# A change to a kernel

A Trainium2 kernel in raw Bass. Each change is traced through the code before it is run; then its result is given, and at the end why.

## The inputs

From the reference program:

~~~python
kernel_name = 'mk_adaln_d1_jaxref_r8_56bee1'
~~~

The reference program's inputs, by name, type and shape:

~~~text
L0_attn_x: float32 [1, 2048, 256]
L0_attn_q_w: float32 [256, 256]
L0_attn_k_w: float32 [256, 256]
L0_attn_v_w: float32 [256, 256]
L0_attn_g_w: float32 [256, 256]
L0_attn_out_w: float32 [256, 256]
L0_attn_fc1_w: float32 [256, 1024]
L0_attn_fc1_b: float32 [1024]
L0_attn_fc2_w: float32 [1024, 256]
L0_attn_fc2_b: float32 [256]
L0_attn_retn_norm_w: float32 [256]
L0_attn_final_norm_w: float32 [256]
L0_ffn_gate_w: float32 [16, 256]
L0_ffn_expert_gate_up: float32 [16, 352, 256]
L0_ffn_expert_down: float32 [16, 256, 176]
L0_ffn_shared_gate_up: float32 [1408, 256]
L0_ffn_shared_down: float32 [256, 704]
L0_ffn_shared_gate_vec: float32 [1, 256]
L0_c: float32 [1, 256]
L0_wmod: float32 [256, 1536]
~~~

## The kernel

This version passes the check below. Parts that the changes do not touch are left out, as marked.

~~~python
from contextlib import ExitStack
from dataclasses import dataclass
import numpy as np
import concourse.bass as bass
from concourse import mybir
F32 = mybir.dt.float32
F32R = mybir.dt.float32r
ALU = mybir.AluOpType
ACT = mybir.ActivationFunctionType
AX = mybir.AxisListType
P = 128
N = 2048
E = 256
KB = E // P
NT = N // P
H = 16
DH = E // H
PAIRS = H // 2
STRIP = 32
F = 1024
FB = F // P
NX = 16
NR = NX + 1
TOPK = 4
I = 176
IT = I - P
GU = 2 * I
SI = 704
SBLOCKS = 6
SFULL = SI // P
SREST = SI - SFULL * P
HROWS = P // 2
ETILES = N * TOPK // P + NX
EUSED = ETILES - 1
ROW = E + 4
SPARE = N * TOPK
REGION = N + P
EMPTY = NX * REGION
G = 512
NG = N // G
# ... lines 41 to 46 stand in the diff
    f32 = np.float32
    angle = (f32(1.0) / f32(10000.0) ** np.linspace(0.0, 1.0, DH // 2, dtype=f32)).astype(f32)
    phase = (np.arange(N, dtype=f32)[:, None] * angle[None, :]).astype(f32)
    cos = np.repeat(np.cos(phase), 2, axis=1).astype(f32)
# ... lines 51 to 59 left out
    same = (np.arange(P)[:, None] // DH == np.arange(H)[None, :] % (H // 2)).astype(f32)
# ... lines 61 to 80 left out
class Stage:
# ... lines 82 to 86 left out
    done: dict
    ahead: object = None
    rows: object = None
# ... lines 90 to 97 left out
def build(nc, io, out):
# ... lines 99 to 101 left out
    with ctx:
        scopes = [ctx]
        home = {}
        def sb(name, shape, dt=F32, side="left"):
            size = 4 * int(np.prod(shape[1:]))
            tensor = scopes[-1].enter_context(nc.sbuf_tensor(name, shape, dt, side=side))
            home[name] = nc.sbuf_base - size if side == "left" else nc.sbuf_top
            return tensor
        phase_sems = []
        def sem(name):
            phase_sems.append(nc.alloc_semaphore(name))
# ... lines 113 to 119 left out
        def wait(eng, s, value):
            if isinstance(value, int) and value <= 0:
                return
            eng.wait_ge(s, value)
        bank = [ctx.enter_context(nc.psum_tensor(f"bank{b}", [P, 512], F32)) for b in range(8)]
        ident = sb("ident", [P, P])
        neghalf, eps = sb("neghalf", [P, H]), sb("eps", [P, H])
        gb = sb("gb", [P, E])
        weights = sb("weights", [P, TOPK, NT])
# ... lines 129 to 135 stand in the diff
                scopes.append(attended)
                modb = sb("modb", [P, 6, E])
                h_all = sb("h_all", [P, NT, E])
                x2T = [sb(f"x2T_{n}", [P, KB, N], F32R) for n in ("hi", "lo")]
# ... lines 140 to 143 left out
                a1 = [sb(f"a1_{n}", [P, RING1, G], F32R) for n in ("hi", "lo")]
                near = mlp_buffers(sb)
                def at(name, shape, dt=F32):
                    offset = place[0]
                    place[0] = offset + 4 * int(np.prod(shape[1:])) + 31 & ~31
                    return nc.alloc_sbuf_tensor_at(name, shape, dt, offset=offset)
# ... lines 150 to 153 left out
                rows = sb("rows", [P, NT, ROW], side="right")
# ... lines 155 to 164 left out
                retention = attention(nc, io, at, sem, wait, alone, bank, ident, neghalf, eps, modb, gb, h_all, x2T, wf1, wf2, wmod, w2_32)
                forward = mlp(nc, io, sem, wait, alone, bank, ident, neghalf, modb, h_all, x2T, wf1, wf2, act1, a1, near, early, h3T,
                              rows, logits, order, chosen, before_tile, ebefore, wsg, dram, s_filled, retention.done)
# ... lines 168 to 191 left out
            place = [home["modb"]]
            def put(name, shape, dt=F32):
                home[name] = place[0] + 31 & ~31
                place[0] = home[name] + 4 * int(np.prod(shape[1:]))
                return nc.alloc_sbuf_tensor_at(name, shape, dt, offset=home[name])
            wgu = [put("wgu_hi", [P, KB, NX, GU], F32R)]
            assert place[0] >= home["x2T_hi"]
            last = forward.rows(NT - TPG)
            shared = shared_and_dispatch(nc, io, put, sem, wait, alone, bank, gb, weights, tile_expert, tile_row, h3T, rows, logits,
                                         order, chosen, before_tile, ebefore, wsg, wgu, dram, s_filled, s_down, home, last)
            assert place[0] <= home["b1"]
            wgu.append(put("wgu_lo", [P, KB, NX, GU], F32R))
            wgu.append(nc.alloc_sbuf_tensor_at("wgu_raw", [P, KB, NX, GU], F32, offset=home["wgu_lo"]))
            assert place[0] <= home["wsg_lo"]
            experts = experts_and_combine(nc, io, sem, wait, alone, bank, ident, gb, weights, tile_expert, tile_row, wgu, rows, dram,
                                          s_down, out, home, shared.done)
# ... lines 208 to 228 left out
def attention(nc, io, sb, sem, wait, alone, bank, ident, neghalf, eps, modb, gb, h_all, x2T, wf1, wf2, wmod, w2_32):
# ... lines 230 to 257 left out
    sg = sb("sg", [P, 2, E])
# ... lines 259 to 272 left out
    S = {n: sem("s_" + n) for n in names}
# ... lines 274 to 287 left out
    def sync(sp, mlp):
        def load_x(t, p):
            wait(sp, S["h1"], per(1, t - 2))
            sp.dma_start(xt[:, p, :], x_tiles[t, :, :]).then_inc(S[f"x_in{p}"], 16)
        def load_trig(t, p):
            wait(sp, S["rope"], per(3, t - 2))
            sp.dma_start(trig[:, p, :, :], io["t_trig"][t, :, :, :]).then_inc(S[f"trig_in{p}"], 16)
        sp.dma_start(ccol[:, :], io["L0_c"]).then_inc(S["vecs"], 16)
        sp.dma_start(rw[:, :], io["L0_attn_retn_norm_w"]).then_inc(S["vecs"], 16)
        mlp.ahead.load_spare()
        load_x(0, 0)
        for k in range(KB):
            sp.dma_start(wq32[:, k, :], io["qkvg"][k * P:k * P + P, :]).then_inc(S[f"wq_in{k}"], 16)
# ... lines 301 to 304 left out
        sp.dma_start(wo32[:, :, :], io["L0_attn_out_w"].rearrange("(k p) n -> p k n", p=P)).then_inc(S["wo_in"], 16)
        load_trig(1, 1)
        sp.dma_start(fw[:, :], io["L0_attn_final_norm_w"]).then_inc(S["fw_in"], 16)
        sp.wait_ge(S["h"], 1)
        sp.dma_start(w2_32, io["L0_attn_fc2_w"].rearrange("(k p) n -> p k n", p=P)).then_inc(S["w2_in"], 16)
        sp.dma_start(w1_32[:, :, :], io["L0_attn_fc1_w"].rearrange("(k p) n -> p k n", p=P)).then_inc(S["w1_in"], 16)
# ... lines 311 to 532 left out
    def vector(dve, mlp):
# ... lines 534 to 661 left out
        def body(t, p, live):
            q = 1 - p
            first = isinstance(t, int) and t == 0
# ... lines 665 to 723 left out
    def tensor(pe, mlp):
        def modulation(c):
            for k in range(KB):
                mm = nc.tensor.matmul(b_mod[c][:, :], scol[:, k:k + 1].broadcast_to([P, P]), wmod[:, k, 512 * c:512 * c + 512],
# ... lines 728 to 755 left out
        def project_out(t, p, behind=2):
            pe.wait_ge(S["yT_lo"], per(1, t))
            wait(pe, S["x2_lo"], per(1, t - behind))
            for k in range(KB):
                mm = product3(b_out[:, 0:E], [a[:, k, :] for a in yT], [w[:, k, :] for w in wo], k == 0, k == KB - 1)
            mm.then_inc(S["out_ps"], 1)
        def retain(t, p):
            pe.wait_ge(S["qT"], per(1, t))
            wait(pe, S["state"], per(1, t - 1))
            for g in range(4):
                mm = nc.tensor.matmul(b_o[:, g * P:g * P + P], state[:, 4 * g:4 * g + 4, :], qT[:, g // 2, :],
                                      start=(g == 0), stop=(g == 3), skip_group_check=True)
            mm.then_inc(S["inter"], 1)
        def scores(t, p):
# ... lines 770 to 773 left out
            for c in range(KB):
                for e in range(2):
                    for r in range(4):
                        dims = slice(STRIP * r, STRIP * r + STRIP)
                        col = (2 * c + e) * P
                        mm = nc.tensor.matmul(b_s[r][:, col:col + P], kT[e][dims, c, :], qT[dims, c, :], start=True, stop=True)
# ... lines 780 to 788 left out
        def project_qk(t, p):
            pe.wait_ge(S["hT_lo"], per(1, t))
            for k in range(KB):
                mm = product3(b_qk[:, :], [a[:, p, k, :] for a in hT], [w[:, k, 0:512] for w in wq], k == 0, k == KB - 1)
            mm.then_inc(S["qk_ps"], 1)
        def project_vg(t, p):
            wait(pe, S["m1"], per(1, t - 1))
            for k in range(KB):
                mm = product3(b_vg[:, :], [a[:, p, k, :] for a in hT], [w[:, k, 512:1024] for w in wq], k == 0, k == KB - 1)
            mm.then_inc(S["vg_ps"], 1)
        def attend(t, p):
            for pair in ((2, 1), (0, 3)):
                pe.wait_ge(S[f"m{pair[0]}"], per(1, t))
                pe.wait_ge(S[f"m{pair[1]}"], per(1, t))
                for c in range(KB):
                    for row in pair:
                        for e in range(2):
                            h = 8 * c + 2 * row + e
                            strip = STRIP * (h % 4)
                            mm = nc.tensor.matmul(b_o[strip:strip + STRIP, (h // 4) * P:(h // 4) * P + P], vpad[:, p, h, :],
# ... lines 809 to 815 left out
        def state_update(t, p):
            for a in range(2):
                mm = nc.tensor.matmul(b_st[:, a * 8 * (DH + 1):(a + 1) * 8 * (DH + 1)],
                                      qk[:, p, E + a * P:E + a * P + P], vpad[:, p, 8 * a:8 * a + 8, 0:DH + 1],
                                      start=(isinstance(t, int) and t == 0 and a == 0), stop=(isinstance(t, int) and t == NT - 1 and a == 1),
                                      skip_group_check=True)
# ... lines 822 to 890 left out
def mlp(nc, io, sem, wait, alone, bank, ident, neghalf, modb, h_all, x2T, wf1, wf2, act1, a1, near, early, h3T,
        rows, logits, order, chosen, before_tile, ebefore, wsg, dram, s_filled, before):
    b1, b2, wr, xt, res, (st6, mv, ve, rstd), xn, hT32, fill, spare = near
    RING = RING1
    h3 = early[:, 0:TPG * E].rearrange("p (t e) -> p t e", e=E)
    versus = early[:, TPG * E:(TPG + 2) * E].rearrange("p (t e x) -> p t e x", t=2, x=NX)
    STAGE = 10
    stage = rows[:, STAGE:NT, :].rearrange("p t c -> p (t c)")[:, 0:2 * KB * GU].rearrange("p (c k n) -> p c k n", c=2, k=KB)
# ... lines 899 to 901 left out
    S = {n: sem("m_" + n) for n in names}
# ... lines 903 to 905 left out
    outs = [[bank[3], bank[0]], [bank[1], bank[4]]]
    b_tr, b_lg = bank[2], bank[6]
    SKEW = 2
# ... lines 909 to 913 left out
    def chunk(n):
        cols = slice(n * GU, n * GU + GU)
        return stage[:, n % 2, :, :], [w[:, :, cols] for w in wsg]
# ... lines 917 to 1002 left out
    def scalar(act):
        for g in range(1, NG):
            for b in range(FB):
                gelu(g, b)
                if g == 1 and b < SCH:
                    st, dst = chunk(b)
# ... lines 1009 to 1012 left out
    def split(g, b):
        dve, n = nc.vector, g * FB + b
        dve.wait_ge(S["a_hi"], n + 1)
        nc.vector.tensor_tensor(a1[1][:, b % RING, :], act1[:, b % 2, :], a1[0][:, b % RING, :].bitcast(F32), ALU.subtract).then_inc(S["a_lo"], 1)
    ahead.split = lambda b: split(0, b)
    def vector(dve):
# ... lines 1019 to 1021 left out
        for g in range(1, NG):
            for b in range(FB):
                if g == 1 and 0 < b <= SCH:
                    st, dst = chunk(b - 1)
                    dve.wait_ge(S["w_hi"], b)
                    nc.vector.tensor_tensor(dst[1], st, dst[0].bitcast(F32), ALU.subtract).then_inc(S["w_lo"], 1)
# ... lines 1028 to 1051 left out
    def first_product(g, b):
# ... lines 1053 to 1059 left out
        for k in range(KB):
            m = slice(b * P, b * P + P)
            for i, (wn, xn_) in enumerate(((0, 0), (0, 1), (1, 0))):
                mm = nc.tensor.matmul(hidden[b % 2][:, :], wf1[wn][:, k, m], x2T[xn_][:, k, cols],
                                      start=(k == 0 and i == 0), stop=(k == KB - 1 and i == 2))
        mm.then_inc(S["f_ps"], 1)
    def second_product(g, b):
        pe, n = nc.tensor, g * FB + b
        pe.wait_ge(S["a_lo"], n + 1)
        if n == 0:
            pe.wait_ge(before["m3"], NT)
            pe.wait_ge(before["state"], NT)
        elif n == FB:
            pe.wait_ge(before["oT"], NT)
            pe.wait_ge(before["yT_lo"], NT)
        if b == 0:
            wait(pe, S["x3"], (g - 1) * TPG)
        for i in range(TPG):
            dst = outs[g % 2][i // 2][:, (i % 2) * E:(i % 2) * E + E]
            cols = slice(i * P, i * P + P)
            for j, (an, wn) in enumerate(((0, 0), (0, 1), (1, 0))):
                mm = nc.tensor.matmul(dst, a1[an][:, b % RING, cols], wf2[wn][:, b, :],
                                      start=(b == 0 and j == 0 and i % 2 == 0), stop=(b == FB - 1 and j == 2), skip_group_check=True)
        mm.then_inc(S["fc2"], 1)
    ahead.first_product, ahead.second_product = lambda b: first_product(0, b), lambda b: second_product(0, b)
    def tensor(pe):
        for g in range(1, NG):
            for b in range(FB):
# ... lines 1088 to 1094 left out
                if g == 1 and b == TAIL:
                    pe.wait_ge(before["x2_lo"], NT)
                    pe.wait_ge(before["x2"], NT)
# ... lines 1098 to 1105 left out
    def rows_from(first):
        return normalised_rows(nc, sem, wait, alone, neghalf, ident, modb, h_all, near, early, h3T, rows, logits, order, chosen, before_tile,
# ... lines 1108 to 1126 left out
def normalised_rows(nc, sem, wait, alone, neghalf, ident, modb, h_all, near, early, h3T, rows, logits, order, chosen, before_tile,
# ... lines 1128 to 1131 left out
    sp, pool, act, dve, pe = nc.sync, nc.gpsimd, nc.scalar, nc.vector, nc.tensor
    later = first > 0
    S = S if S else {n: sem("n_" + n) for n in ROW_STEPS}
# ... lines 1135 to 1138 left out
    def store(t, i):
# ... lines 1140 to 1142 left out
        sp.dma_start(rows[:, t, 0:E], h3[:, i, :]).then_inc(S[f"row_out{i}"], 16)
# ... lines 1144 to 1155 left out
    def add_residual(g, i):
        t = g * TPG + i
        if not later:
            dve.wait_ge(S["fc2"], per(FB, g))
            dve.wait_ge(S["res"], per(1, t))
        nc.vector.tensor_tensor(h_all[:, t, :], outs[g % 2][i // 2][:, (i % 2) * E:(i % 2) * E + E], res[:, i, :], ALU.add).then_inc(S["x3"], 1)
    def stats(g, i):
# ... lines 1163 to 1170 left out
        nc.vector.tensor_scalar(ve[:, p, :], mv[:, p, 1:2], EPS, None, ALU.add).then_inc(S["ve"], 1)
    def centre(g, i):
        t, p = g * TPG + i, i % 2
        wait(dve, S["h3"], upto(t - 2))
        nc.vector.scalar_tensor_tensor(xn[:, p, :], h_all[:, t, :], mv[:, p, 0:1], modb[:, 4, :], ALU.subtract, ALU.mult).then_inc(S["xn"], 1)
    def modulate(g, i):
# ... lines 1177 to 1180 left out
        wait(dve, S[f"row_out{i}"], (g - first // TPG) * 16)
        nc.vector.scalar_tensor_tensor(h3[:, i, :], xn[:, p, :], rstd[:, p, :], modb[:, 3, :], ALU.mult, ALU.add).then_inc(S["h3"], 1)
    def low_part(g, i):
        t, p = g * TPG + i, i % 2
        dve.wait_ge(S["hi"], upto(t))
        cols = slice(t * P, t * P + P)
        nc.vector.tensor_tensor(h3T[1][:, :, cols], hT32[:, p, :, :], h3T[0][:, :, cols].bitcast(F32), ALU.subtract).then_inc(S["lo"], 1)
# ... lines 1188 to 1191 left out
    def compare(g, h):
        t, u = g * TPG + 2 * h, g * 2 + h - pair0
        two = slice(t, t + 2)
        dve.wait_ge(S["lg"], t + 2 - kept)
        nc.vector.tensor_tensor(versus[:, :, :, :], logits[:, two, 0:NX].unsqueeze(2).broadcast_to([P, 2, NX, NX]),
                                logits[:, two, 0:NX].unsqueeze(3).broadcast_to([P, 2, NX, NX]), ALU.subtract).then_inc(S["versus"], 1)
        dve.wait_ge(S["versus"], u + 1)
        nc.vector.scalar_tensor_tensor(versus[:, :, :, :], ebefore[:, :, :].unsqueeze(1).broadcast_to([P, 2, NX, NX]), -TINY,
                                       versus[:, :, :, :], ALU.mult, ALU.is_lt).then_inc(S["ahead"], 1)
    def choose(g, h):
        t, u = g * TPG + 2 * h, g * 2 + h - pair0
        two = slice(t, t + 2)
        dve.wait_ge(S["ahead"], u + 1)
        nc.vector.tensor_reduce(order[:, two, :], versus[:, :, :, :], AX.X, ALU.add).then_inc(S["order"], 1)
# ... lines 1206 to 1208 left out
        for n in range(2):
            wait(dve, S["before"], 2 * u + n)
            nc.vector.tensor_tensor(before_tile[:, t + n + 1, :], before_tile[:, t + n, :], chosen[:, t + n, :], ALU.add).then_inc(S["before"], 1)
# ... lines 1212 to 1218 left out
    def route(g, i):
# ... lines 1220 to 1222 left out
        for k in range(KB):
            mm = nc.tensor.matmul(b_lg[:, 0:NR], hT32[:, p, k, :], wr[:, k, :], start=(k == 0), stop=(k == KB - 1))
        mm.then_inc(S["lg_ps"], 1)
    return Rows(S, store, inverse_std, evacuate, add_residual, stats, centre, modulate, low_part, keep_logits, compare, choose, transpose_h3, route)
def shared_and_dispatch(nc, io, sb, sem, wait, alone, bank, gb, weights, tile_expert, tile_row, h3T, rows, logits,
                        order, chosen, before_tile, ebefore, wsg, wgu, dram, s_filled, s_down, home, last):
    INT = mybir.dt.int32
    NB, LAST = SBLOCKS, SBLOCKS - 1
    bank = [bank[n] for n in (0, 3, 5, 7, 1, 4, 2, 6)]
    LG = NG - 1
    RING, SKEW = 3, 2
    wsd = [sb(f"wsd_{n}", [P, NB, E], F32R) for n in ("hi", "lo")]
    hid = sb("hid", [P, 2, G])
    a1 = [sb(f"s_a1_{n}", [P, RING, G], F32R) for n in ("hi", "lo")]
    stage = sb("stage", [P, 2, 2, E])
    wsd_raw = nc.alloc_sbuf_tensor_at("wsd_raw", [P, NB, E], F32, offset=home["wsd_lo"])
# ... lines 1239 to 1244 stand in the diff
    same_row = table[:, 2 * NX + ETILES:2 * NX + ETILES + NT * NX]
    region, steps, tile_no = table[:, 0:NX], table[:, NX:2 * NX], table[:, 2 * NX:2 * NX + ETILES]
    dest, unfilled = sb("dest", [P, TOPK, NT], INT), sb("unfilled", [P, NX], INT)
    best = sb("best", [P, NT])
    pick, slot = sb("pick", [P, NT, NX]), sb("slot", [P, TOPK, NT], INT)
    early_slots = nc.alloc_sbuf_tensor_at("early_slots", [P, EARLY, NX], F32, offset=home["fill"])
# ... lines 1251 to 1254 left out
    behind, needed = sb("behind", [NX, RESULT_QUEUES]), sb("needed", [NX, RESULT_QUEUES], INT)
    wsum, wrec = sb("wsum", [P, NT]), sb("wrec", [P, NT])
    names = """tab_in ones down_in0 down_in1 down_in2 gu_in0 gu_in1 gu_in2 gu_in3 wd_in0 wd_in1 wd_in2 wd_in3 w_hi wd_lo w_lo z_ps g_ps u_ps act hid a_hi a_lo fc2 x_in0 x_in1 x_in2 x_in3 sh x4 x4_out0 x4_out1 x4_out2 x4_out3
        chain ez exps rank_ps count_ps base_ps tiles_ps first slots pad col tiles free gain weighed""".split()
    S = {n: sem("r_" + n) for n in names}
    s_sent = [sem(f"r_sent{t}") for t in range(NT)]
    gate_b, up_b, b_rank, b_count = bank[0:2], bank[2:4], bank[6], bank[7]
    outs = [bank[4:6], bank[6:8]]
# ... lines 1263 to 1265 left out
    def groups(body):
        for g in range(NG):
            body(g, g % 2)
    def chunk(n):
        b = 2 * n
        return (io["shared_d"][b * P:(b + 2) * P, :].rearrange("(b p) n -> p b n", p=P),
                wsd_raw[:, b:b + 2, :], [w[:, b:b + 2, :] for w in wsd])
    DOWN = NCHUNKS + NX
    PAIRED = [(e // 2) * 2 + (e % 2) * NX // 2 for e in range(NX // 2)]
    def pieces(g, b):
# ... lines 1276 to 1278 left out
    def piece(n):
# ... lines 1280 to 1284 left out
        return (wda_raw[:, e:e + 2, :] if d < NX // 2 - 2 else stage[:, d % 2, :, :], [w[:, e:e + 2, :] for w in wda],
                S[f"wd_in{d // 2}"], 16 * 2)
    def sync(sp):
        def load_down(n):
            src, st, _ = chunk(n)
            sp.dma_start(st, src).then_inc(S[f"down_in{n}"], 16)
        experts_gu = io["expert_gu"].rearrange("(k p) e n -> e p k n", p=P)
        def load_piece(n):
            st, _, landed, _ = piece(n)
            src = experts_gu[n - NCHUNKS, :, :, :] if n < DOWN else io["expert_d"][0:P, PAIRED[n - DOWN]:PAIRED[n - DOWN] + 2, :]
            sp.dma_start(st, src).then_inc(landed, 16)
        def load_x3(g, i):
            wait(sp, S[f"x4_out{i}"], g * 16)
            sp.dma_start(x4[:, i, :], x3_tiles[g * TPG + i, :, :]).then_inc(S[f"x_in{i}"], 16)
        def store_x4(g, i):
            sp.wait_ge(S["x4"], g * TPG + i + 1)
            sp.dma_start(x4_tiles[g * TPG + i, :, :], x4[:, i, :]).then_inc(S[f"x4_out{i}"], 16)
        def fill_up(e):
            row = sp.value_load(first_free[0:1, e:e + 1], min_val=0, max_val=EMPTY)
            sp.dma_start(dram["dispatched"][bass.ds(row, P), 0:E], gb[:, :]).then_inc(s_filled, 16)
            with nc.allow_non_contiguous_dma(reason="one index per row"):
                sp.dma_start(dram["dispatched"][bass.ds(row, P), E:E + 1].bitcast(INT), unfilled[:, e:e + 1]).then_inc(s_filled, 16)
        def body(g, q):
            if g:
                sp.wait_ge(S["g_ps"], NB * g)
# ... lines 1310 to 1329 left out
        for dst, name in ((later, "t_later"), (table, "t_route"), (dest, "t_dest"), (unfilled, "t_unfilled")):
            sp.dma_start(dst[tuple([slice(None)] * len(dst.shape))], io[name]).then_inc(S["tab_in"], 16)
        for n in range(NCHUNKS):
            load_down(n)
        for i in range(TPG):
            last.store(NT - TPG + i, i)
        groups(body)
# ... lines 1337 to 1342 stand in the diff
            sp.dma_start(x4_tiles[NT - TPG + i, :, :], x4[:, i, :]).then_inc(S[f"x4_out{i}"], 16)
    def gpsimd(pool):
        nc.gpsimd.memset(rows[:, :, E:ROW], 0.0).then_inc(S["pad"], 1)
        nc.gpsimd.memset(ones[:, :], 1.0).then_inc(S["ones"], 1)
# ... lines 1347 to 1349 left out
        def low_down(n):
            _, st, dst = chunk(n)
            pool.wait_ge(S["w_hi"], n + 1)
            nc.gpsimd.tensor_tensor(dst[1], st, dst[0].bitcast(F32), ALU.subtract).then_inc(S["wd_lo"], 1)
        PACE = 4
        sent = [0]
        def number(k, tiles):
            for t in tiles:
                wait(pool, s_sent[t], 16 * k)
            cols = slice(tiles[0], tiles[-1] + 1)
            nc.gpsimd.tensor_copy(rows[:, cols, E:E + 1].bitcast(INT), dest[:, k, cols].unsqueeze(2)).then_inc(S["col"], 1)
        def send(k, tiles, numbered, ready):
            pool.wait_ge(S["col"], numbered)
            pool.wait_ge(S["slots"], ready)
            for t in tiles:
# ... lines 1365 to 1367 left out
                pool.indirect_dma_start(out=dram["dispatched"], out_offset=bass.IndirectOffsetOnAxis(ap=slot[:, k, t:t + 1], axis=0),
                                        in_=rows[:, t, :], in_offset=None).then_inc(s_sent[t], 16)
# ... lines 1370 to 1390 left out
        done = 2 * TOPK
        number(0, near2)
        number(0, far2)
        send(0, near2, done + 1, TOPK + 1)
        send(0, far2, done + 2, TOPK + 1)
        for k in range(1, TOPK):
            number(k, near2)
            send(k, near2, done + 2 * k + 1, TOPK + k + 1)
            number(k, far2)
            send(k, far2, done + 2 * k + 2, TOPK + k + 1)
        for t in range(NT):
            pool.wait_ge(s_sent[t], 16 * TOPK)
    def scalar(act):
        def split(st, dst, landed, count):
            act.wait_ge(landed, count)
            nc.scalar.copy(dst[0], st).then_inc(S["w_hi"], 1)
        def exponentials():
            act.wait_ge(S["ez"], 1)
            nc.scalar.activation(ez[:, :, :], ez[:, :, :], ACT.Exp).then_inc(S["exps"], 1)
            nc.scalar.activation(sgate[:, :], logits[:, :, NX], ACT.Exp, scale=-1.0).then_inc(S["exps"], 1)
        def high_down(n):
            _, st, dst = chunk(n)
            split(st, dst, S[f"down_in{n}"], 16)
        def silu(g, b):
            n, m = g * NB + b, P if b < LAST else HROWS
            act.wait_ge(S["g_ps"], n + 1)
            wait(act, S["a_lo"], n - 1)
            nc.scalar.activation(hid[P - m:P, b % 2, :], gate_b[b % 2][0:m, :], ACT.Silu).then_inc(S["act"], 1)
        def high(g, b):
            n, m = g * NB + b, P if b < LAST else HROWS
            act.wait_ge(S["hid"], n + 1)
            wait(act, S["fc2"], n - 2)
            nc.scalar.copy(a1[0][0:m, b % RING, :], hid[0:m, b % 2, :]).then_inc(S["a_hi"], 1)
# ... lines 1424 to 1436 left out
        def body(g, q):
            for b in range(3 if g == 0 else 0, NB):
                silu(g, b)
                high(g, b)
                if g == 0 and b == NB - 1:
                    exponentials()
                for n in pieces(g, b):
                    if n >= DOWN + NX // 2 - 2:
                        act.wait_ge(S["g_ps"], NB * NG)
                    split(*piece(n))
        groups(body)
    def vector(dve):
        def low(st, dst, n):
            dve.wait_ge(S["w_hi"], n + 1)
            nc.vector.tensor_tensor(dst[1], st, dst[0].bitcast(F32), ALU.subtract).then_inc(S["w_lo"], 1)
        done = [0]
        def chain(ins):
            done[0] += 1
            ins.then_inc(S["chain"], 1)
            dve.wait_ge(S["chain"], done[0])
# ... lines 1457 to 1462 left out
        def rank_early():
# ... lines 1464 to 1466 left out
            nc.vector.tensor_tensor(early_slots[:, :, :], ranked, region.unsqueeze(1).broadcast_to([P, EARLY, NX]), ALU.add).then_inc(S["first"], 1)
            dve.wait_ge(S["first"], 1)
# ... lines 1469 to 1480 left out
        def tiles_of_experts():
            dve.wait_ge(S["count_ps"], 1)
            nc.vector.tensor_tensor(first_free[:, :], b_count[0:1, NX:2 * NX], region[0:1, :], ALU.add).then_inc(S["free"], 1)
# ... lines 1484 to 1486 left out
            nc.vector.tensor_scalar(gain[:, 1:2], used[:, :], -float(P), float(REGION), ALU.mult, ALU.add).then_inc(S["gain"], 1)
        def ends_of_experts():
# ... lines 1489 to 1493 left out
            nc.vector.tensor_scalar(needed[:, :], behind[:, :], -16.0, 16.0 * (ETILES // RESULT_QUEUES), ALU.mult, ALU.add).then_inc(S["tiles"], 1)
        def experts_of_tiles():
            dve.wait_ge(S["tiles_ps"], 1)
            nc.vector.tensor_scalar(tile_expert[0:1, :], b_count[0:1, 0:ETILES], NX - 1.0, None, ALU.min).then_inc(S["tiles"], 1)
            nc.vector.scalar_tensor_tensor(tile_row[0:1, :], tile_no[0:1, :], float(P), b_count[0:1, ETILES:2 * ETILES], ALU.mult, ALU.add).then_inc(S["tiles"], 1)
        def less_best():
            chain(nc.vector.tensor_reduce(best[:, :], logits[:, :, 0:NX], AX.X, ALU.max))
            nc.vector.tensor_tensor(ez[:, :, :], logits[:, :, 0:NX], best[:, :].unsqueeze(2).broadcast_to([P, NT, NX]), ALU.subtract).then_inc(S["ez"], 1)
# ... lines 1502 to 1508 left out
        def share():
            chain(nc.vector.tensor_reduce(wsum[:, :], weights[:, :, :].rearrange("p k t -> p t k"), AX.X, ALU.add))
            chain(nc.vector.reciprocal(wrec[:, :], wsum[:, :]))
            nc.vector.tensor_tensor(weights[:, :, :], weights[:, :, :], wrec[:, :].unsqueeze(1).broadcast_to([P, TOPK, NT]), ALU.mult).then_inc(S["weighed"], 1)
        def product(g, b):
            n = g * NB + b
            dve.wait_ge(S["act"], n + 1)
            if b < LAST:
                dve.wait_ge(S["u_ps"], g * LAST + b + 1)
                nc.vector.tensor_tensor(hid[:, b % 2, :], hid[:, b % 2, :], up_b[b % 2][:, :], ALU.mult).then_inc(S["hid"], 1)
            else:
                nc.vector.tensor_tensor(hid[0:HROWS, b % 2, :], hid[HROWS:P, b % 2, :], gate_b[b % 2][HROWS:P, :], ALU.mult).then_inc(S["hid"], 1)
        def low_hidden(g, b):
            n = g * NB + b
            dve.wait_ge(S["a_hi"], n + 1)
            wait(dve, S["fc2"], n - 2)
            if b < LAST:
                nc.vector.tensor_tensor(a1[1][:, b % RING, :], hid[:, b % 2, :], a1[0][:, b % RING, :].bitcast(F32), ALU.subtract).then_inc(S["a_lo"], 1)
            else:
                nc.vector.tensor_tensor(a1[0][HROWS:P, b % RING, :], hid[0:HROWS, b % 2, :], a1[0][0:HROWS, b % RING, :].bitcast(F32),
                                        ALU.subtract).then_inc(S["a_lo"], 1)
        def add_shared(g, i, q):
            t, p = g * TPG + i, i % 2
            dve.wait_ge(S["fc2"], per(NB, g))
            wait(dve, S["x4"], per(1, t - 2))
            nc.vector.scalar_tensor_tensor(sh[:, p, :], outs[q][i // 2][:, (i % 2) * E:(i % 2) * E + E], sgate[:, bass.ds(t, 1)],
                                           gb[:, :], ALU.mult, ALU.mult).then_inc(S["sh"], 1)
            dve.wait_ge(S["sh"], per(1, t))
            dve.wait_ge(S[f"x_in{i}"], g * 16 + 16)
            nc.vector.tensor_tensor(x4[:, i, :], sh[:, p, :], x4[:, i, :], ALU.add).then_inc(S["x4"], 1)
# ... lines 1539 to 1599 left out
        def body(g, q):
            if g == 0:
                first_blocks()
            for b in range(3 if g == 0 else 0, NB):
                if b == SKEW and g > 0:
                    for i in range(TPG):
                        add_shared(g - 1, i, 1 - q)
                hidden(g, b)
                route(g, b)
                for n in pieces(g, b):
# ... lines 1610 to 1617 stand in the diff
            cols = slice(tiles[0], tiles[-1] + 1)
            nc.tensor.matmul(b_rank[:, 0:width], ones[:, :], before_tile[:, cols, :], start=True, stop=False)
            nc.tensor.matmul(b_rank[:, 0:width], later[:, :], chosen[:, cols, :], start=False, stop=True).then_inc(S["rank_ps"], 1)
        def early_ranks():
# ... lines 1622 to 1624 left out
        def count():
            pe.wait_ge(last.S["before"], 2 + TPG)
# ... lines 1627 to 1637 left out
        def first_product(g, b):
            n = g * NB + b
            cols = bass.ds(g * G, G)
            for part, dst, done in ((0, gate_b, "g_ps"), (SFULL * P, up_b, "u_ps")):
                if b == LAST and done == "u_ps":
                    continue
                start = part + b * P if b < LAST else 2 * SFULL * P
                wait(pe, S["act" if done == "g_ps" and b != 1 else "hid"], n - 1)
                for k in range(KB):
                    for i, (wn, xn_) in enumerate(((0, 0), (0, 1), (1, 0))):
                        mm = nc.tensor.matmul(dst[b % 2][:, :], wsg[wn][:, k, start:start + P], h3T[xn_][:, k, cols],
                                              start=(k == 0 and i == 0), stop=(k == KB - 1 and i == 2))
                mm.then_inc(S[done], 1)
        def second_product(g, b, q):
            n = g * NB + b
            if isinstance(g, int) and g == 0:
                pe.wait_ge(S["wd_lo"], b // 2 + 1)
            pe.wait_ge(S["a_lo"], n + 1)
            if g == 0 and b == 0:
                pe.wait_ge(last.S["x3"], TPG)
            if b == 0:
                wait(pe, S["sh"], (g - 1) * TPG)
                if isinstance(g, int) and g == 1:
# ... lines 1661 to 1667 stand in the diff
        first_product(0, 0)
        early_ranks()
        pe.wait_ge(S["first"], 1)
        last.transpose_h3(LG, 0)
# ... lines 1672 to 1674 left out
        second_product(0, 0, 0)
# ... lines 1676 to 1678 left out
        second_product(0, 1, 0)
# ... lines 1680 to 1683 left out
        second_product(0, 2, 0)
# ... lines 1685 to 1687 left out
        second_product(0, 3, 0)
        base_of_experts()
        def body(g, q):
            for b in range(NB if g else 0):
                first_product(g, b)
                if g == 1 and b == 0:
                    tiles_of_experts()
                if b >= SKEW:
                    second_product(g, b - SKEW, q)
# ... lines 1697 to 1705 stand in the diff
    bank = [bank[n] for n in (0, 3, 5, 7, 1, 4, 2, 6)]
    XR, YR = 16, RESULT_QUEUES
    TROWS = P // 2
    place = [0]
    def at(name, shape, dt=F32):
        offset = place[0] + 31 & ~31
        place[0] = offset + 4 * int(np.prod(shape[1:]))
        return nc.alloc_sbuf_tensor_at(name, shape, dt, offset=offset)
    wda = before["wda"]
    place[0] = home["wsg_lo"]
    xe = [at(f"xe{r}", [P, ROW]) for r in range(XR)]
# ... lines 1717 to 1722 stand in the diff
    hT = [at(f"e_hT_{n}", [P, 4, 2 * P], F32R) for n in ("hi", "lo")]
    yb = at("yb", [P, YR, E])
    names = "x4_in w_hi w_lo zero xT_ps x_hi x_lo gu_ps sg hx hT_ps h_hi h_lo y_ps y".split()
    S = {n: sem("e_" + n) for n in names}
    s_in = [sem(f"e_in{r}") for r in range(XR)]
    s_sent = [sem(f"e_sent{r}") for r in range(YR)]
    QUARTER = NT // 4
    s_ys = [[sem(f"c_ys{k}_{q}") for q in range(4)] for k in range(TOPK)]
    s_sum = [sem(f"c_sum{k}") for k in range(TOPK)]
    s_diag, s_used, s_mixed, s_last = sem("c_diag"), sem("c_used"), sem("c_mixed"), sem("c_last")
    SUMMED, MIXED = range(0, NT, 2), range(1, NT, 2)
    DIAGS = 8
    diag = nc.alloc_sbuf_tensor_at("diag", [P, DIAGS, P], F32, offset=home["s_x4"])
    s_out = sem("c_out")
    flat = [w[:, :, :, :].rearrange("p k e n -> p k (e n)").bitcast(F32) for w in wgu[0:2]]
    assert NT * E <= (NX - TOPK + 1) * GU
    ys = [flat[k // 2][:, k % 2, 0:NT * E].rearrange("p (t e) -> p t e", e=E) for k in range(TOPK)]
    acc = wda[1][:, :, :].bitcast(F32)
    res = dram["results"][0:N * TOPK, :].rearrange("(t p k) e -> k p t e", k=TOPK, p=P)
    out_tiles = out.rearrange("a (t p) e -> (a t) p e", p=P)
    t_bank, gu_bank, hT_bank, y_bank = bank[0:2], bank[2:4], bank[4:6], bank[6:8]
    mixed_bank = bank
    dispatched = dram["dispatched"]
# ... lines 1746 to 1752 stand in the diff
    def sent(j, r):
        return (j - r % YR) * (16 // YR) + 16
    def pipeline(eng, body):
# ... lines 1756 to 1763 left out
    def sync(sp):
        sp.wait_ge(before["g_ps"], SBLOCKS * NG)
        sp.wait_ge(before["tiles"], 3)
        def body(j, r, live):
            if live(0):
# ... lines 1769 to 1776 stand in the diff
                for i in range(TPG):
                    sp.wait_ge(before[f"x4_out{i}"], 16 * NG)
                sp.wait_ge(S["w_lo"], NCH)
                sp.dma_start(rows[:, :, 0:E], dram["x4_rows"].rearrange("(t p) e -> p t e", p=P)).then_inc(S["x4_in"], 16)
        pipeline(nc.sync, body)
        for k in range(TOPK):
            if k < TOPK - 1:
                e = NX - TOPK + k
                counts = [sp.value_load(before["needed"][e:e + 1, r:r + 1], min_val=16 * (N // P // YR), max_val=16 * (ETILES // YR)) for r in range(YR)]
# ... lines 1786 to 1788 left out
                sp.wait_ge(s_sent[r], counts[r])
            for q in range(4):
                tiles = slice(q * QUARTER, (q + 1) * QUARTER)
                sp.dma_start(ys[k][:, tiles, :], res[k, :, tiles, :]).then_inc(s_ys[k][q], 16)
# ... lines 1793 to 1798 stand in the diff
            pool.indirect_dma_start(out=dram["results"], out_offset=bass.IndirectOffsetOnAxis(ap=xe[r][:, E:E + 1].bitcast(INT), axis=0),
                                    in_=yb[:, r % YR, :], in_offset=None).then_inc(s_sent[r % YR], 16)
        def body(j, r, live):
            if live(LAG): send(j - LAG, (r - LAG) % XR)
        pipeline(nc.gpsimd, body)
        for r in range(YR):
# ... lines 1805 to 1813 stand in the diff
        def high_x(j, p):
            act.wait_ge(S["xT_ps"], per(1, j))
            wait(act, S["gu_ps"], per(1, j - 2))
            nc.scalar.copy(xT[0][:, p, :, :], t_bank[p][:, 0:E]).then_inc(S["x_hi"], 1)
        def silu(j, p):
            act.wait_ge(S["gu_ps"], per(1, j))
            wait(act, S["hx"], per(1, j - 2))
            nc.scalar.activation(sg[:, p, :], gu_bank[p][:, 0:I], ACT.Silu).then_inc(S["sg"], 1)
        def high_h(j, p, q):
            act.wait_ge(S["hT_ps"], per(1, j))
            wait(act, S["y_ps"], per(1, j - 4))
# ... lines 1825 to 1835 stand in the diff
            for n, t in enumerate(MIXED):
                c = k * len(MIXED) + n
                wait(act, s_used, c - DIAGS + 1)
                nc.scalar.activation(diag[:, c % DIAGS, :], ident[:, :], ACT.Identity, scale=weights[:, k, t:t + 1]).then_inc(s_diag, 1)
# ... lines 1840 to 1846 left out
    def vector(dve):
        def low_w(n):
            dve.wait_ge(S["w_hi"], n + 1)
            st, dst = chunk(n)
            nc.vector.tensor_tensor(dst[TROWS:P], st[TROWS:P], dst[TROWS:P].bitcast(F32), ALU.subtract).then_inc(S["w_lo"], 1)
        dve.wait_ge(S["zero"], 1)
        def low_x(j, p):
            dve.wait_ge(S["x_hi"], per(1, j))
            nc.vector.tensor_tensor(xT[1][:, p, :, :].rearrange("p k s -> p (k s)"), t_bank[p][:, 0:E],
                                    xT[0][:, p, :, :].bitcast(F32).rearrange("p k s -> p (k s)"), ALU.subtract).then_inc(S["x_lo"], 1)
        def product(j, p):
            dve.wait_ge(S["sg"], per(1, j))
            wait(dve, S["hT_ps"], per(1, j - 2))
            nc.vector.tensor_tensor(hx[:, p, 0:P], sg[:, p, 0:P], gu_bank[p][:, I:I + P], ALU.mult)
            twice = hx[:, p, P:2 * P].rearrange("p (n c) -> p n c", n=2)[:, :, 0:IT]
            nc.vector.tensor_tensor(twice, sg[:, p, P:I].unsqueeze(1).broadcast_to([P, 2, IT]),
                                    gu_bank[p][:, I + P:GU].unsqueeze(1).broadcast_to([P, 2, IT]), ALU.mult).then_inc(S["hx"], 1)
        def low_h(j, p, q):
            dve.wait_ge(S["h_hi"], per(1, j))
            nc.vector.tensor_tensor(hT[1][:, q, :], hT_bank[p][:, 0:2 * P], hT[0][:, q, :].bitcast(F32), ALU.subtract).then_inc(S["h_lo"], 1)
        def result(j, r):
            dve.wait_ge(S["y_ps"], per(1, j))
            wait(dve, s_sent[r % YR], sent(j - YR, r))
# ... lines 1870 to 1881 stand in the diff
            for n, t in enumerate(SUMMED):
                dve.wait_ge(s_ys[k][t // QUARTER], 16)
                if k:
                    dve.wait_ge(s_sum[k - 1], n + 1)
                nc.vector.scalar_tensor_tensor(acc[:, t, :], ys[k][:, t, :], weights[:, k, t:t + 1],
                                               acc[:, t, :] if k else rows[:, t, 0:E], ALU.mult, ALU.add).then_inc(s_sum[k], 1)
                if k == TOPK - 1:
                    dve.wait_ge(s_mixed, n + 1)
                    nc.vector.tensor_tensor(acc[:, t + 1, :], mixed_bank[n][:, 0:E], rows[:, t + 1, 0:E], ALU.add).then_inc(s_last, 1)
    def tensor(pe):
        pe.wait_ge(before["tiles"], 3)
        def transpose_x(j, r):
            if isinstance(j, int) and j < 2:
                pe.wait_ge(before["act"], SBLOCKS * NG - 1 + j)
                pe.wait_ge(before["hid"], SBLOCKS * NG - 1 + j)
            pe.wait_ge(s_in[r], (j - r) * (16 // XR) + 16)
            wait(pe, S["x_lo"], per(1, j - 2))
            for k in range(KB):
                tr = nc.tensor.transpose(t_bank[r % 2][:, k * P:k * P + P], xe[r][:, k * P:k * P + P], ident[:, :])
            tr.then_inc(S["xT_ps"], 1)
# ... lines 1902 to 1906 left out
        def gate_up(j, p, e):
            pe.wait_ge(S["x_lo"], per(1, j))
            wait(pe, S["hx"], per(1, j - 2))
            for k in range(KB):
                for i, (xn_, wn) in enumerate(((0, 0), (0, 1), (1, 0))):
                    mm = nc.tensor.matmul(gu_bank[p][:, 0:GU], xT[xn_][:, p, k, :], wgu[wn][:, k, e, :],
                                          start=(k == 0 and i == 0), stop=(k == KB - 1 and i == 2))
            mm.then_inc(S["gu_ps"], 1)
        def transpose_h(j, p):
            if isinstance(j, int) and j == 0:
                pe.wait_ge(before["sh"], NT - TPG)
            pe.wait_ge(S["hx"], per(1, j))
            wait(pe, S["h_lo"], per(1, j - 2))
            for k in range(2):
                tr = nc.tensor.transpose(hT_bank[p][:, k * P:k * P + P], hx[:, p, k * P:k * P + P], ident[:, :])
            tr.then_inc(S["hT_ps"], 1)
        def down(j, r, e):
            p = r % 2
            pe.wait_ge(S["h_lo"], per(1, j))
            wait(pe, S["y"], per(1, j - 2))
            for i, (hn, wn) in enumerate(((0, 0), (0, 1), (1, 0))):
                nc.tensor.matmul(y_bank[p][:, 0:E], hT[hn][:, r % 4, 0:P], wda[wn][:, e, :], start=(i == 0), stop=False)
            for hn in range(2):
                mm = nc.tensor.matmul(y_bank[p][:, 0:E], hT[hn][:, r % 4, P:2 * P], wdt[:, e, :], start=False, stop=(hn == 1))
            mm.then_inc(S["y_ps"], 1)
# ... lines 1932 to 1937 stand in the diff
                pe.wait_ge(before["w_lo"], before["pieces"])
                pe.wait_ge(before["sh"], NT)
            if live(LAG): down(j - LAG, (r - LAG) % XR, expert((r - LAG) % XR))
            if live(2): transpose_h(j - 2, r % 2)
        pipeline(nc.tensor, body)
        for k in range(TOPK):
            for n, t in enumerate(MIXED):
                c = k * len(MIXED) + n
                if k == 0 and n == 0:
                    pe.wait_ge(S["h_lo"], EUSED)
# ... lines 1948 to 1951 left out
                mm = nc.tensor.matmul(mixed_bank[n][:, 0:E], diag[:, c % DIAGS, :], ys[k][:, t, :], start=(k == 0), stop=(k == TOPK - 1))
                if k < TOPK - 1:
                    mm.then_inc(s_used, 1)
                else:
                    mm.then_inc(s_mixed, 1)
# ... lines 1957 to 1959 left out
def kernel(**inputs):
# ... lines 1961 to 1975 left out
    rest[0:IT] = rest[HROWS:HROWS + IT] = arrays["expert_d"][P:I]
    arrays["expert_rest"] = rest
    arrays["shared_d"] = flat(np.concatenate([down, down[full:SI]]))
    arrays.update(shape_tables())
    io = {n: nc.dram_tensor(n, a.shape, mybir.dt.from_np(a.dtype), kind="ExternalInput").ap() for n, a in arrays.items()}
    out = nc.dram_tensor("out", (1, N, E), F32, kind="ExternalOutput").ap()
    build(nc, io, out)
    r = _run(nc, [arrays], core_ids=[0])
    return r.results[0]["out"]
~~~

## The check

Each version is built for the chip and then run in the instruction-level simulator with its race detector on. The run must end, and the outputs must be finite and agree with the reference within bounds. A version can fail by a data race, a semaphore race, a deadlock, NaN or inf, wrong values, a read of memory that it has not written, or a refusal by the build. The simulator fills memory that was never written with NaN and refuses most reads of bytes that still belong to an earlier tile.

## Change 1, to the kernel above

~~~diff
--- before.py
+++ after.py
@@ -41,6 +41,7 @@
 TPG = G // P
 EARLY = NT - TPG - 2
 RESULT_QUEUES = 4
+REST_ORDER = (1, 3, 0, 2)
 EPS = 1e-5
 TINY = float(np.finfo(np.float32).tiny)
 def shape_tables():
@@ -129,7 +130,7 @@
         tile_expert = sb("tile_expert", [P, ETILES], mybir.dt.int32)
         tile_row = sb("tile_row", [P, ETILES], mybir.dt.int32)
         s_filled = nc.alloc_semaphore("filled")
-        s_down = nc.alloc_semaphore("down_in")
+        s_down = [nc.alloc_semaphore(f"down_in{n}") for n in range(4)]
         late = ctx.enter_context(ExitStack())
         with ExitStack() as routed:
             with ExitStack() as attended:
@@ -1239,6 +1240,7 @@
     wda_raw = nc.alloc_sbuf_tensor_at("wda_raw", [P, NX, E], F32, offset=home["h3T_lo"])
     wda = [nc.alloc_sbuf_tensor_at(f"wda_{n}", [P, NX, E], F32R, offset=home[f"h3T_{n}"]) for n in ("hi", "lo")]
     x4, sh = sb("s_x4", [P, TPG, E]), sb("sh", [P, 2, E])
+    sh_last = nc.alloc_sbuf_tensor_at("sh_last", [P, TPG, E], F32, offset=home["stage"])
     sgate = sb("sgate", [P, NT])
     later, ones = sh[:, 0, 0:P], sh[:, 0, P:2 * P]
     table = sb("table", [P, 2 * NX + ETILES + NT * NX])
@@ -1337,6 +1339,8 @@
         sp.wait_ge(s_filled, 16 * (NX // 4 + 2 * NX))
         for t in range(NT):
             sp.wait_ge(s_sent[t], 16 * TOPK)
+        for n in REST_ORDER:
+            sp.dma_start(rows[:, 4 * n:4 * n + 4, 0:E], io["expert_rest"][:, 4 * n:4 * n + 4, :]).then_inc(s_down[n], 16)
     def store_last(sp):
         for i in range(TPG):
             sp.wait_ge(S["x4"], NT - TPG + i + 1)
@@ -1610,8 +1614,24 @@
                     st, dst, _, _ = piece(n)
                     low(st, dst, n)
         groups(body)
+    def scale_last(dve, i):
+        t = NT - TPG + i
+        dve.wait_ge(S["fc2"], NB * NG)
+        nc.vector.scalar_tensor_tensor(sh_last[:, i, :], outs[(NG - 1) % 2][i // 2][:, (i % 2) * E:(i % 2) * E + E], sgate[:, t:t + 1],
+                                       gb[:, :], ALU.mult, ALU.mult).then_inc(S["sh"], 1)
+    def add_last(pool, i):
+        pool.wait_ge(S["sh"], NT - TPG + i + 1)
+        pool.wait_ge(S[f"x_in{i}"], 16 * NG)
+        nc.gpsimd.tensor_tensor(x4[:, i, :], sh_last[:, i, :], x4[:, i, :], ALU.add).then_inc(S["x4"], 1)
+    def last_product(pe):
+        q = (NG - 1) % 2
+        pe.wait_ge(S["a_lo"], NB * NG)
         for i in range(TPG):
-            add_shared(NG - 1, i, (NG - 1) % 2)
+            dst = outs[q][i // 2][:, (i % 2) * E:(i % 2) * E + E]
+            for wn in range(2):
+                mm = nc.tensor.matmul(dst, a1[0][:, LAST % RING, i * P:i * P + P], wsd[wn][:, LAST, :],
+                                      start=False, stop=(wn == 1), skip_group_check=True)
+        mm.then_inc(S["fc2"], 1)
     def tensor(pe):
         def ranks(tiles):
             width = len(tiles) * NX
@@ -1661,7 +1681,7 @@
                     pe.wait_ge(S["tiles"], 3)
             for i in range(TPG):
                 dst = outs[q][i // 2][:, (i % 2) * E:(i % 2) * E + E]
-                for an, wn, m in ((0, 0, P), (0, 1, P), (1, 0, P)) if b < LAST else ((0, 0, P), (0, 1, HROWS)):
+                for an, wn, m in ((0, 0, P), (0, 1, P), (1, 0, P)) if b < LAST else ((0, 0, P), (0, 1, P)):
                     mm = nc.tensor.matmul(dst, a1[an][0:m, b % RING, i * P:i * P + P], wsd[wn][0:m, b, :],
                                           start=(b == 0 and an + wn == 0 and i % 2 == 0), stop=(b == LAST and wn == 1), skip_group_check=True)
             mm.then_inc(S["fc2"], 1)
@@ -1697,9 +1717,8 @@
                 else:
                     second_product(g - 1, NB - SKEW + b, 1 - q)
         groups(body)
-        for b in range(NB - SKEW, NB):
-            second_product(NG - 1, b, (NG - 1) % 2)
-    done = dict(S, store_last=store_last, needed=needed, wda=wda, pieces=NX + NX // 2)
+        second_product(NG - 1, LAST - 1, (NG - 1) % 2)
+    done = dict(S, store_last=store_last, scale_last=scale_last, add_last=add_last, last_product=last_product, needed=needed, wda=wda, pieces=NX + NX // 2)
     return Stage(sync, gpsimd, scalar, vector, tensor, done)
 def experts_and_combine(nc, io, sem, wait, alone, bank, ident, gb, weights, tile_expert, tile_row, wgu, rows, dram, s_down, out, home, before):
     INT = mybir.dt.int32
@@ -1717,6 +1736,7 @@
     xT = [at(f"xT_{n}", [P, 2, KB, P], F32R) for n in ("hi", "lo")]
     place[0] = home["hid"]
     wdt = at("wdt", [P, NX, E], F32R)
+    assert home["s_a1_hi"] == home["hid"] + 16 * E and home["s_a1_lo"] == home["hid"] + 40 * E
     place[0] = home["ebefore"]
     sg, hx = at("e_sg", [P, 2, I]), at("hx", [P, 2, 2 * P])
     place[0] = home["wsd_hi"]
@@ -1746,7 +1766,8 @@
     NCH = 4
     LAG = 4
     def chunk(n):
-        c = slice(4 * n, 4 * n + 4)
+        first = 4 * REST_ORDER[n]
+        c = slice(first, first + 4)
         return rows[:, c, 0:E], wdt[:, c, :]
     def sent_in_all(r):
         return (EUSED - r + YR - 1) // YR * 16
@@ -1769,8 +1790,6 @@
                 wait(sp, s_sent[r % YR], sent(j - XR, r))
                 row = sp.value_load(tile_row[0:1, bass.ds(j, 1)], min_val=0, max_val=EMPTY + (NX - 1) * P)
                 sp.dma_start(xe[r][:, 0:E + 1], dispatched[bass.ds(row, P), 0:E + 1]).then_inc(s_in[r], 16)
-            if isinstance(j, int) and j == 3:
-                sp.dma_start(rows[:, :, 0:E], io["expert_rest"]).then_inc(s_down, 16)
             if isinstance(j, int) and j == 7:
                 before["store_last"](sp)
             if isinstance(j, int) and j == XR - 1:
@@ -1793,6 +1812,14 @@
     def gpsimd(pool):
         pool.wait_ge(before["weighed"], 1)
         nc.gpsimd.memset(hx[:, :, :], 0.0).then_inc(S["zero"], 1)
+        def low_w(n):
+            pool.wait_ge(S["w_hi"], n + 1)
+            st, dst = chunk(n)
+            nc.gpsimd.tensor_tensor(dst[TROWS:P], st[TROWS:P], dst[TROWS:P].bitcast(F32), ALU.subtract).then_inc(S["w_lo"], 1)
+        low_w(0)
+        for i in range(TPG):
+            before["add_last"](pool, i)
+        low_w(1)
         def send(j, r):
             pool.wait_ge(S["y"], per(1, j))
             alone(pool)
@@ -1805,9 +1832,9 @@
             pool.wait_ge(s_sent[r], sent_in_all(r))
     def scalar(act):
         def high_w(n):
-            if n == 0:
-                act.wait_ge(s_down, 16)
-                act.wait_ge(before["fc2"], SBLOCKS * NG)
+            act.wait_ge(s_down[REST_ORDER[n]], 16)
+            act.wait_ge(before["fc2"], SBLOCKS * NG - (REST_ORDER[n] != 2))
+            act.wait_ge(before["a_lo"], SBLOCKS * NG - (REST_ORDER[n] in (1, 3)))
             st, dst = chunk(n)
             nc.scalar.copy(dst, st).then_inc(S["w_hi"], 1)
         act.wait_ge(before["weighed"], 1)
@@ -1825,11 +1852,13 @@
             nc.scalar.copy(hT[0][:, q, :], hT_bank[p][:, 0:2 * P]).then_inc(S["h_hi"], 1)
         def body(j, r, live):
             if live(0): high_x(j, r % 2)
+            if isinstance(j, int) and j == 0:
+                high_w(0)
+                high_w(1)
+            if isinstance(j, int) and j in (1, 2):
+                high_w(j + 1)
             if live(1): silu(j - 1, (r - 1) % 2)
             if live(2): high_h(j - 2, r % 2, (r - 2) % 4)
-            if isinstance(j, int) and j in (2, 3):
-                high_w(2 * j - 4)
-                high_w(2 * j - 3)
         pipeline(nc.scalar, body)
         act.wait_ge(S["x4_in"], 16)
         for k in range(TOPK):
@@ -1870,12 +1899,16 @@
             nc.vector.tensor_tensor(yb[:, r % YR, :], y_bank[r % 2][:, 0:E], gb[:, :], ALU.mult).then_inc(S["y"], 1)
         def body(j, r, live):
             if live(0): low_x(j, r % 2)
+            if isinstance(j, int) and j < 2:
+                before["scale_last"](dve, 2 * j)
+                before["scale_last"](dve, 2 * j + 1)
+            if isinstance(j, int) and j == 1:
+                low_w(2)
             if live(1): product(j - 1, (r - 1) % 2)
             if live(2): low_h(j - 2, r % 2, (r - 2) % 4)
+            if isinstance(j, int) and j == 2:
+                low_w(3)
             if live(LAG): result(j - LAG, (r - LAG) % XR)
-            if isinstance(j, int) and j in (2, 3):
-                low_w(2 * j - 4)
-                low_w(2 * j - 3)
         pipeline(nc.vector, body)
         dve.wait_ge(S["x4_in"], 16)
         for k in range(TOPK):
@@ -1932,6 +1965,8 @@
         def body(j, r, live):
             if live(0): load_expert(j, r)
             if live(0): transpose_x(j, r)
+            if isinstance(j, int) and j == 0:
+                before["last_product"](pe)
             if live(1): gate_up(j - 1, (r - 1) % 2, expert((r - 1) % XR))
             if isinstance(j, int) and j == LAG:
                 pe.wait_ge(S["w_lo"], NCH)
~~~

### Trace

1. The hunks in order.
- `REST_ORDER = (1, 3, 0, 2)`.
- `s_down` becomes four semaphores.
- `sh_last` [P, 4, E] lies over `stage`.
- The shared-stage SP loads `expert_rest` into `rows` in four quarters, one semaphore each.
- The trailing `add_shared` loop becomes `scale_last` (DVE) and `add_last` (Pool). `last_product` is added for PE.
- The LAST block's lo product uses m = P instead of HROWS.
- The shared PE tail keeps only b = LAST-1.
- An assert on the `a1` offsets.
- `chunk(n)` follows `REST_ORDER`.
- The old `expert_rest` load is removed.
- Pool runs `low_w(0)`, four `add_last`, then `low_w(1)`.
- `high_w` gets per-chunk waits and moves earlier.
- DVE runs `scale_last`, `low_w(2)` and `low_w(3)`.
- PE runs `last_product` at j = 0.

2. Layout of `wdt` from `home["hid"]`, at 1 KiB per expert. `hid` is 4 KiB, experts 0-3. `s_a1_hi` is 3·512·4 = 6 KiB, experts 4-9, with slot 0 = 4-5, slot 1 = 6-7 and slot 2 = 8-9. `s_a1_lo` starts at expert 10: slot 0 = 10-11, slot 1 = 12-13, slot 2 = 14-15. The assert reads 16·256 = 4096 and 40·256 = 10240, and both agree. All earlier sizes are multiples of 32, so no padding enters.

3. The `high_w` waits, with NB·NG = 24. Blocks of g = 3 are n = 18..23, and the slot is b % 3.
- Chunk 0 is quarter 1, experts 4-7, hi slots 0 and 1. The last users are b = 3 and 4 (n = 21, 22). It waits `fc2` ≥ 23 and `a_lo` ≥ 23, which cover the PE and DVE reads through n = 22.
- Chunk 1 is quarter 3, experts 12-15, lo slots 1 and 2. Slot 1 was last read at n = 22. Lo slot 2 was last read at b = 2, since LAST uses only `a1[0]`. `fc2` ≥ 23 covers both.
- Chunk 2 is quarter 0, `hid`. It waits `a_lo` ≥ 24, the last read of `hid` in `low_hidden(3, 5)`.
- Chunk 3 is quarter 2, experts 8-11, which holds hi slot 2. `last_product` reads `a1[0][:, LAST % RING, ...]` = slot 2 and brings `fc2` to 24. Chunk 3 waits `fc2` ≥ 24, so this closes.

4. Do the `low_w` counts match? `w_hi` is raised by ACT alone, in order n = 0, 1, 2, 3, so `wait_ge(w_hi, n + 1)` names chunk n. `w_lo` now has two incrementers, Pool (0, 1) and DVE (2, 3). The printed waits, from PE at j == LAG and SP at j = XR-1, are both `w_lo` ≥ NCH = 4, the full total, which only all four increments reach. The four chunks are disjoint column ranges.

5. Are Pool's operands legal? `low_w` has in0 = `rows` (SBUF, fp32), in1 = the fp32 view of `wdt`, and an F32R output. All start at partition 64. The shared stage's `low_down` has the same operand types, and nothing here is in PSUM. `add_last` reads `sh_last` and `x4`, both SBUF. Consecutive Pool instructions use matching partitions per core: `add_last` writes `x4[:, i]` for distinct i and `low_w` writes `wdt`, so no core reads what another just wrote.

6. Does `sh_last` over `stage` race? `stage` [P, 2, 2, E] is 4 KiB, equal to `sh_last`. It holds pieces d ≥ NX//2-2: the DMA lands, ACT `split` reads, then DVE `low` waits `w_hi` and reads. The ACT read has completed before DVE's `low` runs, through `w_hi`. DVE's own `low` read comes earlier in the strict-FIFO DVE queue than `scale_last`, a write after a read on one engine with `low_x(0)` and waits in between. `sh_last` is written under its own name before Pool reads it, gated by `sh` ≥ 13+i.

7. `sh` and `x4` counts. `add_shared` for g = 0..2 gives `sh` = 12 and `x4` = 12, and `scale_last` takes `sh` to 13..16, all on DVE. Pool's `x4` increments 13..16 follow `sh` ≥ 13. DVE's twelfth `x4` increment belongs to an instruction well ahead of `scale_last(0)` in the same FIFO, so waits for ≤ 12 are met by DVE first. `store_last` waits 13+i, met in Pool order. `add_last` waits `x_in{i}` ≥ 64, the same value as the old g·16+16 at g = 3. The dropped `wait x4` guarded the two-slot `sh`. `sh_last` has four slots, each written once.

8. PSUM. `outs[1]` is remapped banks 6:8, which in the expert stage are `y_bank`. `hT_bank` is `outs[0]`. `transpose_x` writes `t_bank` (the gate banks) behind `act` and `hid` waits. `last_product` accumulates with `start=False` into banks 2 and 6. Between b = 4 and it, PE issues only a transpose into bank 0, so those bits stay set. `down` first writes `y_bank` at j = 4, behind `before["sh"]` ≥ NT = 16, after all four `scale_last` reads. `transpose_h(0)` needs `sh` ≥ 12, which is already met.

9. The values of m = P. Rows 64-127 of hi slot 2 hold the lo part of the hidden values. `shared_d` is `concatenate([down, down[full:SI]])`, so rows 64-127 of block 5 repeat rows 0-63. `wsd[1]` there is written by `low_down(2)`, covering blocks 4-5 on all partitions. The change only adds a lo·lo term, which improves accuracy. `stop` falls on wn == 1 as before.

10. Deadlock check.
- PE: `transpose_x(0)`, `last_product` (needs `a_lo` 24, from shared DVE), `transpose_x(1)` (no `x_lo` wait), `gate_up(0)` (needs `x_lo` 1).
- ACT: `high_x(0)`, chunks 0 and 1, `high_x(1)`, chunk 2, `silu(0)`, `high_x(2)`, chunk 3.
- DVE: `zero` (Pool's memset, first), `low_x(0)`, `scale_last` 0 and 1 (`fc2` 24), `low_x(1)`, `scale_last` 2 and 3, `low_w(2)` (`w_hi` 3, issued before `silu(0)`), `product(0)`, and later `low_w(3)`.
- Pool: `low_w(0)`, the adds need only DVE j ≤ 1, then `low_w(1)`, before any `send`.
- `s_down` comes from shared SP after the `s_sent` waits. Those depend on shared Pool and on slots from shared DVE, none of which waits on expert work.

No cycle appears.

11. The moved load into `rows[:, ..., 0:E]`. Its readers were the indirect sends, and SP waits `s_sent[t]` ≥ 64 for every t just before it. The `last.store` writes to `rows` were read by those sends, so they came earlier. The later `x4_rows` load waits `w_lo` ≥ 4, after all ACT, DVE and Pool reads. Each quarter has its own semaphore, waited at the full 16. How stages join, and when phase semaphores are cleared, is in left-out lines. `s_down` is allocated outside `sem`.

12. The `wsd` region under `hT`. `hT` is placed at `wsd_hi`, so the reads of the `wsd` region must be over before it is written. `high_h(0)` waits `hT_ps` 1 from `transpose_h(0)`, which PE issues after `last_product`, and matmuls complete in order. `low_h` follows through `h_hi`. This closes.

13. Weighing. No certain fault was found. The riskiest new access is ACT overwriting hi slot 2 while `last_product` reads it, closed by `act.wait_ge(before["fc2"], SBLOCKS * NG - (REST_ORDER[n] != 2))`. Residual risk lies in the second incrementers on `x4` and `w_lo`, and in the `sh_last` alias. The forecast is a pass.

Verdict before the run: it passes the check (chance of passing: 66 in 100).

### Result

The version failed with a data race.

~~~text
RaceCondition: Serialization hazard (Pool instruction with Q7 core 4 writing SBUF partitions 64-79 then Pool instruction with Q7 core 0 writing SBUF partitions 64-79): the earlier instruction is Pool instruction #324 and engine Pool is only synchronized with Pool instructions through #320 when the current instruction issues; two Q7 cores both reading, or both writing, the same 16 SBUF partitions at the same time can corrupt data and hang the Pool engine (seen on trn2 hardware). Make the Pool engine wait for the earlier instruction's completion before it issues the current one.
Earlier instruction:
I-7093 :  PL Memset wait:S[r_weighed]>=1 out=[dt.float32@hx_5332_set:[[512, 128], [1, 512]]] mode=Const constant=0  update:S[e_zero]++1
Current instruction:
I-7095 :  PL TensorTensor wait:S[e_w_hi]>=1 out=[dt.float32r@wdt_5330_set+263168:[[4096, 64], [1, 1024]]] in=[dt.float32@rows_set+267280:[[4160, 64], [260, 4], [1, 256]], dt.float32@wdt_5330_set+263168:[[4096, 64], [1, 1024]]] op=AluOpType.subtract  update:S[e_w_lo]++1
~~~

## Trying a fix

The message pairs Pool's memset of `hx` (I-7093, #324) with the first `low_w` (I-7095). The memset covers 128 partitions, so core 4 writes 64-79. `low_w` starts at partition 64, and cores count from there, so its core 0 writes 64-79. Pool is synchronized only through #320; `w_hi` comes from ACT. The added `low_w(0)` set this off. The next `add_last` again gives core 4 that block, and `low_w(1)` after the adds gives it back to core 0. Every change of start partition needs a completed predecessor. Running memset and adds first, then both `low_w`, leaves one change. `before["x4"]` at NT = 16 is 12 DVE plus 4 Pool increments, so it proves all adds done. A `w_lo` wait between them could count DVE's increment.

~~~diff
--- before.py
+++ after.py
@@ -1817,7 +1817,8 @@
             st, dst = chunk(n)
             nc.gpsimd.tensor_tensor(dst[TROWS:P], st[TROWS:P], dst[TROWS:P].bitcast(F32), ALU.subtract).then_inc(S["w_lo"], 1)
-        low_w(0)
         for i in range(TPG):
             before["add_last"](pool, i)
+        pool.wait_ge(before["x4"], NT)
+        low_w(0)
         low_w(1)
         def send(j, r):
~~~

Memset and adds share core ranges; the full `x4` count separates them from both `low_w`, which share theirs. The first `send` follows `y`, hence PE's wait for `w_lo` 4. The adds need `scale_last` at DVE j = 0 and 1, fed by `last_product` and ACT's `high_x`; none waits for `w_lo`, so no cycle appears. Counts and space stay as they were. A second fault in the moved loads or aliases may still be hidden, which keeps the chance below certainty. Chance of passing: 80 in 100.

The patched version failed with a data race.

~~~text
RaceCondition: Single-core race (core 0)
WRITE(sh_last_5292) without proper synchronization with prior op READ(stage_5285) which is DVE instruction #731, but this WRITE is only synchronized with DVE instructions through #730.
Prior Instruction I-8651 : DVE TensorTensor wait:S[r_w_hi]>=27 out=[dt.float32r@wda_lo_5289_set+3584:[[4096, 128], [1, 512]]] in=[dt.float32@stage_5285_set+512:[[1024, 128], [1, 512]], dt.float32@wda_hi_5288_set+3584:[[4096, 128], [1, 512]]] op=AluOpType.subtract  update:S[r_w_lo]++1
[cut]
~~~

### A second try, on top of the first

The first fault is no longer reported, and another one that it hid now shows. DVE instruction #731, I-8651, is `low` of piece n = 26: it waits `w_hi` 27 and reads `stage` from element 512, slot 1. The new WRITE to `sh_last` is known complete only through #730. The writer's own line is cut; element 512 begins `sh_last` slot 2, so it is likely `scale_last(2)`. Step 6 relied on DVE's queue order, which is no completion. The alias made `scale_last` overwrite `stage` with no wait for that read. `w_lo` counts pieces 3 to 26, since chunks 0 to 2 raise `wd_lo`: 24 = NX + NX // 2, the `pieces` total PE waits at j == LAG. Waiting for it inside `scale_last` covers all four slots and both `stage` halves.

~~~diff
--- before.py
+++ after.py
@@ -1617,4 +1617,5 @@
     def scale_last(dve, i):
         t = NT - TPG + i
+        dve.wait_ge(S["w_lo"], NX + NX // 2)
         dve.wait_ge(S["fc2"], NB * NG)
         nc.vector.scalar_tensor_tensor(sh_last[:, i, :], outs[(NG - 1) % 2][i // 2][:, (i % 2) * E:(i % 2) * E + E], sgate[:, t:t + 1],
~~~

The wait asks for all 24 increments of the shared stage's `w_lo`, so #731 must have completed before any write to `sh_last`. Every such `low` is queued on DVE before `scale_last`, and PE already waits for the same total later, so neither a deadlock nor an uncounted increment appears. The other aliases over `hid` and `a1` are closed by `a_lo` and `fc2`. A third hidden fault remains possible. Chance of passing: 80 in 100.

The patched version passed the check.

The pass confirms the two orderings together: the `x4` wait with the adds moved ahead, and `w_lo` 24 before `scale_last`; the patched version was not run on a chip. The patch orders both reported pairs by completion. For the second pair the run shows what the check refuses, not that a chip would lose the read: the Vector queue is strict FIFO, and `low_x(0)`, `scale_last(0)`, `scale_last(1)` and `low_x(1)` stand between the read and `scale_last(2)`. The patch gives up the place of `low_w(0)` ahead of the adds, so chunk 0's low part now waits for all four adds. That the overwritten slot belongs to `scale_last(2)` rests on element 512, and no run names it.

## Why change 1 failed

The rule is the check's own: two Q7 cores must not both read or both write the same 16 partitions at once, whichever tensors they touch. The Trainium skill, "GPSIMD Engine Reference", agrees that consecutive Pool instructions are no barrier between cores, and the message reports corruption and hangs on trn2 hardware. Before the change `low_w` ran on DVE, behind `dve.wait_ge(S["zero"], 1)`.

The second fault follows another rule: a DVE compute write over bytes that an earlier DVE compute instruction reads under another name needs that read's completion, and the check does not take DVE's queue order for it. Before the change `add_shared` wrote `sh`, which does not lie over `stage`.

The trace in hindsight. Step 5 went wrong: "Consecutive Pool instructions use matching partitions per core". It compared only the data of `add_last` and `low_w`, tested only read after write, and never visited the memset directly in front of `low_w(0)`. It took the core-to-partition mapping as fixed when an instruction starts at partition 64. The printed code showed Pool switching from the 128-partition `hx[:, :, :]` to `[TROWS:P]`, then to the 128-partition `add_last`, then back, with no wait on its own previous instruction.

Step 6 went wrong too: it closed the `sh_last` alias on DVE queue order, with no semaphore after `low`'s read of `stage`. The second run refutes that; with `dve.wait_ge(S["w_lo"], NX + NX // 2)` in `scale_last` the patched version passes.

Step 4's arithmetic holds for the total of 4, but a count of 1 or 2 on `w_lo` could come from DVE alone, so it would not show Pool's own `low_w(0)` done. The byte layout in steps 2 and 3 recounts correctly. Step 13 did name the `sh_last` alias as a residual risk.

To carry over. When an instruction on a partition sub-range such as `[TROWS:P]` is put on Pool, count the cores from each instruction's start partition. Wherever two different cores would both read, or both write, the same 16 partitions, the later instruction needs the earlier one's completion, even when the two touch different tensors or other Pool instructions stand between them. When a new tensor is laid over an old one, look for a completion wait on the old one's last read, on the same engine too.
